# A change to a kernel

A Trainium2 kernel in raw Bass. Each change is traced through the code before it is run; then its result is given, and at the end why.

## The inputs

From the reference program:

~~~python
kernel_name = 'mk_xattn_ffn_d1_seqx_r2_e5b600'
~~~

The reference program's inputs, by name, type and shape:

~~~text
x: float32 [16, 224, 512]
ctx_768: float32 [16, 750, 384]
mask_BxS2_bk0: bool [16, 750]
L0_xattn_W_q: float32 [512, 512]
L0_xattn_W_k: float32 [384, 512]
L0_xattn_W_v: float32 [384, 512]
L0_xattn_W_o: float32 [512, 512]
L0_xattn_b_o: float32 [512]
L0_ffn_Wr: float32 [512, 8]
L0_ffn_W1: float32 [8, 512, 2048]
L0_ffn_W2: float32 [8, 2048, 512]
~~~

## The kernel

This version passes the check below. Parts that the changes do not touch are left out, as marked.

~~~python
from contextlib import ExitStack
import concourse.bass as bass
from concourse import mybir
F32 = mybir.dt.float32
F32R = mybir.dt.float32r
I32 = mybir.dt.int32
U32 = mybir.dt.uint32
U8 = mybir.dt.uint8
ALU = mybir.AluOpType
ACT = mybir.ActivationFunctionType
AX = mybir.AxisListType
B, S, D = 16, 224, 512
SK, DC = 750, 384
# ... lines 14 to 19 left out
KC = 125
NKEY = 2 * KC
DCH, CCH = D // 128, DC // 128
# ... lines 23 to 28 left out
CAPT = (CAP + 127) // 128
BLK = 3
# ... lines 31 to 34 left out
def f32(ap):
    return ap.bitcast(F32)
def wait_unless_first(engine, sem, value):
    if not isinstance(value, int) or value > 0:
        engine.wait_ge(sem, value)
def held(engine, passed, sem, value):
    engine.wait_ge(sem, value)
    engine.sem_inc(passed, 1)
def preamble(nc, T, A):
    with ExitStack() as ctx:
# ... lines 45 to 47 left out
        sem = lambda n: ctx.enter_context(nc.semaphore(n))
        b_in, mask_in, cleared, ident_done = sem("b_in"), sem("mask_in"), sem("cleared"), sem("ident_done")
        flag_step, flag_sum, filled = sem("flag_step"), sem("flag_sum"), sem("filled")
# ... lines 51 to 59 left out
        def _(pool):
            pool.memset(T["ident"][:], 0.0).then_inc(cleared, 1)
# ... lines 62 to 68 left out
        def _(dve):
# ... lines 70 to 72 left out
            nc.vector.tensor_reduce(m01[:, 0:1], mrow[:, 0:SK - NKEY], AX.X, ALU.max).then_inc(flag_step, 1)
            nc.vector.tensor_reduce(m01[:, 1:2], mrow[:, SK - NKEY:SK], AX.X, ALU.max).then_inc(flag_step, 1)
# ... lines 75 to 97 left out
PARTS = {"wv": (0, CCH), "wq": (CCH, DCH), "wk": (CCH + DCH, CCH), "wo": (2 * CCH + DCH, DCH)}
# ... lines 99 to 140 left out
def attention_short(nc, T, A):
    with ExitStack() as ctx:
        def sb(name, shape, dt=F32):
            return ctx.enter_context(nc.sbuf_tensor(name, shape, dt))
        def psum(name):
            return ctx.enter_context(nc.psum_tensor(name, [128, 512], F32))
        def sem(name):
            return ctx.enter_context(nc.semaphore(name))
# ... lines 149 to 152 left out
        xT = [sb(f"xT_{k}", [128, DCH, TP * R], F32R) for k in ("hi", "lo")]
# ... lines 154 to 171 left out
        m_in, xr_in = sem("m_in"), sem("xr_in")
        x2_out, xn2_out = sem("x2_out"), sem("xn2_out")
        proj_mm, proj_hi, proj_done = sem("proj_mm"), sem("proj_hi"), sem("proj_done")
        s_mm, masked, exped, recip, normed = sem("s_mm"), sem("masked"), sem("exped"), sem("recip"), sem("normed")
        t_mm, pt_hi, pt_lo = sem("t_mm"), sem("pt_hi"), sem("pt_lo")
        o_mm, o_hi, o_lo = sem("o_mm"), sem("o_hi"), sem("o_lo")
        st1_done, var1, eps1, rs1_done, xn_done = sem("st1_done"), sem("var1"), sem("eps1"), sem("rs1_done"), sem("xn_done")
        st2_done, var2, eps2, rs2_done, xn2_done = sem("st2_done"), sem("var2"), sem("eps2"), sem("rs2_done"), sem("xn2_done")
        biased, lg_copied, lg_t, mbias, zeros = sem("biased"), sem("lg_copied"), sem("lg_t"), sem("mbias"), sem("zeros")
        passed = sem("passed")
        w_in, w_hi, w_lo = [sem(f"w_in{i}") for i in range(NS)], sem("w_hi_done"), sem("w_lo_done")
        rows = lambda ap, p, t=TP: ap.rearrange("(q t r) d -> q r t d", t=t, r=R)[bass.ds(p, 1)].rearrange("o r t d -> (o r) t d")
# ... lines 184 to 202 left out
        def _(sp):
# ... lines 204 to 206 left out
            def iteration(p, nxt):
                sp.dma_start(xr[:], rows(A["x"], p)).then_inc(xr_in, 16)
# ... lines 209 to 216 left out
                sp.dma_start(rows(A["out"][0:NTOK, :], p), xr[:]).then_inc(x2_out, 16)
                sp.wait_ge(xn2_done, TP * p + TP)
                sp.dma_start(rows(A["xn2"], p), xn2[:]).then_inc(xn2_out, 16)
# ... lines 220 to 222 left out
            for name, (at, n) in PARTS.items():
                for c in range(at, at + n):
                    if c >= NS:
                        sp.wait_ge(w_lo, c - NS + 1)
                    sp.dma_start(ring_slots[c % NS], A[name][(c - at) * 128:(c - at + 1) * 128, :]).then_inc(w_in[c % NS], 16)
# ... lines 228 to 232 left out
        def _(pool):
            def rstd(n, var_sem, mv, rs, e_sem, out_sem, cols):
                pool.wait_ge(var_sem, n)
                nc.gpsimd.tensor_tensor(rs, mv, T["eps"][0:R, 0:cols], ALU.add).then_inc(e_sem, 1)
# ... lines 237 to 240 left out
            def iteration(p, nxt):
                pool.wait_ge(xr_in, 16 * p + 16)
                for t in range(TP):
                    nc.gpsimd.tensor_tensor(xr[:, t, :], xr[:, t, :], T["bias"][:], ALU.add).then_inc(biased, 1)
                for u in range(NU):
                    pool.wait_ge(exped, NU * p + u + 1)
                    nc.gpsimd.tensor_tensor(rsum[:, u % 4, :], ssum[:, u % 4, :], T["minus_one"][0:R, :], ALU.pow).then_inc(recip, 1)
                    pool.wait_ge(recip, NU * p + u + 1)
                    nc.gpsimd.tensor_tensor(P[:, u % 4], P[:, u % 4], rsum[:, u % 4, :].unsqueeze(2).to_broadcast([R, 2, NKEY]),
                                            ALU.mult).then_inc(normed, 1)
# ... lines 251 to 263 left out
        def _(act):
            def split_hi(p, nxt, kind, i):
                act.wait_ge(proj_mm, ring(p, nxt, kind, i) + 1)
                src = bank(p, nxt, kind, i)
                if kind == "fx":
                    nc.scalar.activation(xT[0][:, i, :], src[:, 0:TP * R], ACT.Copy).then_inc(proj_hi, 1)
                elif kind == "fc":
                    nc.scalar.activation(cT[0][:, i, :], src[:, 0:TP * KC], ACT.Copy).then_inc(proj_hi, 1)
                elif kind == "v":
                    nc.scalar.activation(v_sb[0][:, i, :, 0:64], v_half(src, 0), ACT.Copy)
                    nc.scalar.activation(v_sb[0][:, i, :, 128:192], v_half(src, 1), ACT.Copy).then_inc(proj_hi, 1)
                elif kind == "q":
                    nc.scalar.activation(qz[0][0][0:64, i % 2, :], src[0:64, 0:TP * R], ACT.Copy)
                    nc.scalar.activation(qz[1][0][64:128, i % 2, :], src[64:128, 0:TP * R], ACT.Copy).then_inc(proj_hi, 1)
                else:
                    nc.scalar.activation(kT[0][:, i % 2, :], src[:, 0:TP * KC], ACT.Copy).then_inc(proj_hi, 1)
            def iteration(p, nxt):
                for kind, i in split_steps(nxt):
                    if kind in SPLIT:
                        split_hi(p, nxt, kind, i)
                    elif kind == "s":
# ... lines 285 to 289 left out
                        e.then_inc(exped, 1)
                    elif kind == "t":
                        act.wait_ge(t_mm, NU * p + i + 1)
                        nc.scalar.activation(pT[0][:, i % 2, :], psT[i % 2][0:KC, 0:2 * S], ACT.Copy).then_inc(pt_hi, 1)
                    elif kind == "o" and i % 2:
                        j, hp, b = i // 2, i // 4, (i // 2) % 2
                        act.wait_ge(o_mm, NU // 2 * p + j + 1)
                        nc.scalar.activation(oT[0][:, hp, b * S:(b + 1) * S], psO[j % 2][:, 0:S], ACT.Copy).then_inc(o_hi, 1)
            def split_weight(name):
                at, n = PARTS[name]
                for c in range(at, at + n):
                    act.wait_ge(w_in[c % NS], 16 * (c // NS + 1))
                    nc.scalar.activation(T["w_hi"][:, c, :], ring_slots[c % NS], ACT.Copy).then_inc(w_hi, 1)
# ... lines 303 to 314 left out
        def _(dve):
            def split_lo(p, nxt, kind, i):
# ... lines 317 to 330 left out
                nc.vector.tensor_tensor(o, a, f32(h), ALU.subtract).then_inc(proj_done, 1)
# ... lines 332 to 349 left out
            def mask_bias(n):
                dve.wait_ge(m_in, 32 * n)
                nc.vector.tensor_scalar(mb[:], m_sb[:], 1.0, BIG, ALU.subtract, ALU.mult).then_inc(mbias, 1)
                dve.wait_ge(mbias, n)
            def tail_stats(p, nxt, t):
# ... lines 355 to 357 left out
                nc.vector.tensor_tensor(xr[:, t, :], bank(p, nxt, "wo", t)[0:R, :], xr[:, t, :], ALU.add).then_inc(proj_done, 1)
# ... lines 359 to 362 left out
            def tail_apply(p, t):
                dve.wait_ge(rs2_done, TP * p + t + 1)
                nc.vector.tensor_scalar(xn2[:, t, :], xr[:, t, :], mv2[:, t, 0:1], rs2[:, t:t + 1],
                                        ALU.subtract, ALU.mult).then_inc(xn2_done, 1)
            def iteration(p, nxt):
                for kind, i in steps(nxt):
# ... lines 369 to 388 left out
                    elif kind == "t":
                        dve.wait_ge(pt_hi, NU * p + i + 1)
                        nc.vector.tensor_tensor(pT[1][:, i % 2, :], psT[i % 2][0:KC, 0:2 * S], f32(pT[0][:, i % 2, :]),
                                                ALU.subtract).then_inc(pt_lo, 1)
                    elif kind == "o" and i % 2:
                        j, hp, b = i // 2, i // 4, (i // 2) % 2
                        dve.wait_ge(o_hi, NU // 2 * p + j + 1)
                        nc.vector.tensor_tensor(oT[1][:, hp, b * S:(b + 1) * S], psO[j % 2][:, 0:S],
                                                f32(oT[0][:, hp, b * S:(b + 1) * S]), ALU.subtract).then_inc(o_lo, 1)
# ... lines 398 to 423 left out
            def split_weight(name):
                at, n = PARTS[name]
                for c in range(at, at + n):
                    dve.wait_ge(w_hi, c + 1)
                    nc.vector.tensor_tensor(T["w_lo"][:, c, :], ring_slots[c % NS], f32(T["w_hi"][:, c, :]),
                                            ALU.subtract).then_inc(w_lo, 1)
# ... lines 430 to 439 left out
        def _(pe):
            ident = T["ident"]
# ... lines 442 to 447 left out
            def w(name):
                at, n = PARTS[name]
                return [T["w_hi"][:, at:at + n, :], T["w_lo"][:, at:at + n, :]]
            wq, wk, wv, wo = w("wq"), w("wk"), w("wv"), w("wo")
            def proj(p, nxt, kind, i, n):
                at = ring(p, nxt, kind, i)
                out = bank(p, nxt, kind, i)
                if (p is not None or at >= 2) and (kind, i) not in (("tt", 0), ("tt", 1)):
                    last = {("q", 0): ("wo", TP - 1), ("k", 0): ("v", 1), ("tt", 2): ("tt", 0),
                            ("tt", 3): ("tt", 1)}.get((kind, i)) if p is not None else None
                    pe.wait_ge(proj_done, ring(p, nxt, *last) + 1 if last else at - 1)
# ... lines 459 to 496 left out
            def iteration(p, nxt):
                for kind, i in steps(nxt):
                    hp, b, h = i // 4, (i // 2) % 2, i % 2
                    if kind == "s":
# ... lines 501 to 507 left out
                        for it in range(2):
                            at = b * S + it * R
# ... lines 510 to 552 left out
def attention_general(nc, T, A):
    with ExitStack() as ctx:
        def sb(name, shape, dt=F32):
            return ctx.enter_context(nc.sbuf_tensor(f"g_{name}", shape, dt))
        def sem(name):
            return ctx.enter_context(nc.semaphore(f"g_{name}"))
        NK, HALF = SK // KC, SK // 2
# ... lines 560 to 564 left out
        xT, cT = sb("xT", [128, DCH, 2 * R]), sb("cT", [128, CCH, SK])
# ... lines 566 to 570 left out
        w_in, x_in, c_in, m_in, xr_in, out_done, xn2_out = (sem("w_in"), sem("x_in"), sem("c_in"), sem("m_in"), sem("xr_in"),
                                                            sem("out_done"), sem("xn2_out"))
        made, taken, step, masked, exped, normed = sem("made"), sem("taken"), sem("step"), sem("masked"), sem("exped"), sem("normed")
        passed = sem("passed")
        var, eps, rs_done, xn_done, x2_done, xn2_done = (sem("var"), sem("eps"), sem("rs_done"), sem("xn_done"), sem("x2_done"),
                                                         sem("xn2_done"))
# ... lines 577 to 580 left out
        def _(sp):
            sp.wait_ge(T["x_in"], 16)
            sp.wait_ge(T["c_in"], 32)
            for name, (at, n) in PARTS.items():
                sp.dma_start(w[:, at:at + n, :], A[name].rearrange("(c p) n -> p c n", p=128)).then_inc(w_in, 16)
            clear_dump_rows(sp, T, A)
            with sp.Fori(0, B) as b:
                rows = lambda ap: ap.rearrange("(q t r) d -> q r t d", t=2, r=R)[bass.ds(b, 1)].rearrange("o r t d -> (o r) t d")
                sp.wait_ge(taken, 1 + TAKEN * b)
                sp.dma_start(x_sb[:], rows(A["x"])).then_inc(x_in, 16)
                sp.dma_start(xr[:], rows(A["x"])).then_inc(xr_in, 16)
                sp.dma_start(c_sb[:], A["ctx"].rearrange("q (c r) d -> q r c d", r=KC)[bass.ds(b, 1)]
                             .rearrange("o r c d -> (o r) c d")).then_inc(c_in, 16)
                sp.dma_start(m_sb[:], A["mask"][bass.ds(b, 1), :].partition_broadcast(R)).then_inc(m_in, 16)
                sp.wait_ge(x2_done, 2 * b + 2)
                sp.dma_start(rows(A["out"][0:NTOK, :]), xr[:]).then_inc(out_done, 16)
                sp.wait_ge(xn2_done, 2 * b + 2)
                sp.dma_start(rows(A["xn2"]), xn2[:]).then_inc(xn2_out, 16)
# ... lines 599 to 601 left out
        def _(pool):
            def rstd(n, cols, v, r):
                pool.wait_ge(var, n)
                nc.gpsimd.tensor_tensor(r, v, T["eps"][0:R, 0:cols], ALU.add).then_inc(eps, 1)
# ... lines 606 to 612 left out
        def _(act):
            with act.Fori(0, B) as b:
                for i in range(2 * H):
                    act.wait_ge(masked, 2 * H * b + i + 1)
                    nc.scalar.activation(P[:], P[:], ACT.Exp, bias=nmin[:, 2:3], scale=-1.0, accum_out=ssum[:, 0:1]).then_inc(exped, 1)
        @block.vector
        def _(dve):
            dve.sem_inc(taken, 1)
            with dve.Fori(0, B) as b:
                done = [0]
                def then(ins):
                    done[0] += 1
                    ins.then_inc(step, 1)
# ... lines 626 to 634 left out
                for it in range(2):
                    nc.vector.tensor_scalar(x_sb[:, it, :], x_sb[:, it, :], mv[:, it, 0:1], rs[:, it:it + 1],
                                            ALU.subtract, ALU.mult).then_inc(xn_done, 1)
# ... lines 638 to 640 left out
                for n, (kind, i, it) in enumerate(ORDER):
# ... lines 642 to 657 left out
                    elif kind == "s":
# ... lines 659 to 664 left out
                        dve.wait_ge(exped, 2 * H * b + 2 * i + it + 1)
                        nc.vector.reciprocal(ssum[:, 1:2], ssum[:, 0:1]).then_inc(normed, 1)
# ... lines 667 to 676 left out
                    elif kind == "wo":
                        nc.vector.tensor_tensor(xr[:, it, :], ps[0][0:R, :], xr[:, it, :], ALU.add).then_inc(x2_done, 1)
# ... lines 679 to 682 left out
                        nc.vector.tensor_scalar(xn2[:, it, :], xr[:, it, :], mv[:, it, 0:1], rs[:, it:it + 1],
                                                ALU.subtract, ALU.mult).then_inc(xn2_done, 1)
# ... lines 685 to 687 left out
                        last = nc.vector.tensor_copy(T["logits"][:, :, bass.ds(2 * b + it, 1)].rearrange("p e o -> p (e o)"),
                                                     ps[0][0:R, 0:E])
# ... lines 690 to 693 left out
        def _(pe):
            ident = T["ident"]
# ... lines 696 to 700 left out
            with pe.Fori(0, B) as b:
                for n, (kind, i, it) in enumerate(ORDER):
# ... lines 703 to 710 left out
                    elif kind == "cT":
                        pe.wait_ge(c_in, 16 * b + 16)
                        for j in range(NK):
                            at = j % (NK // 2) * KC
# ... lines 715 to 727 left out
                    elif kind == "pT":
                        for j in range(NK):
                            at = j % (NK // 2) * R
# ... lines 731 to 742 left out
def over_experts(ap):
    return ap.rearrange("p e t -> p t e")
def each_expert(ap):
    return ap.unsqueeze(1).to_broadcast([R, E, NT])
# ... lines 747 to 750 left out
PIECES = 4
WPAIRS = FCH // 2
EARLY = 2
# ... lines 754 to 760 left out
def load_pair(sp, T, A, e, pair):
    w = A["w1"][bass.ds(e, 1)].rearrange("o (c p) f -> p (o c) f", p=128)
    sp.dma_start(T["stage"][:, pair % 2, 0:2, :].rearrange("p j (c f) -> p (j c) f", c=2),
                 w[:, :, pair * 256:(pair + 1) * 256]).then_inc(T["w_in"][pair % 2], 16)
    w = A["w2"][bass.ds(e, 1)].rearrange("o (c p) n -> p (o c) n", p=128)
    sp.dma_start(T["stage"][:, pair % 2, 2:4, :], w[:, 2 * pair:2 * pair + 2, :]).then_inc(T["w_in"][pair % 2], 16)
def split_pair_hi(act, nc, T, e, pair, j):
    act.wait_ge(T["w_in"][pair % 2], 32 * (WPAIRS // 2 * e + pair // 2 + 1))
    nc.scalar.activation(piece(T, 0, pair, j), staged(T, pair, j), ACT.Copy).then_inc(T["w_hi_done"], 1)
def split_pair_lo(engine, T, e, pair, j):
    engine.wait_ge(T["w_hi_done"], PIECES * (WPAIRS * e + pair) + j + 1)
    engine.tensor_tensor(piece(T, 1, pair, j), staged(T, pair, j), f32(piece(T, 0, pair, j)), ALU.subtract).then_inc(T["w_lo_done"], 1)
def select(dve, nc, T, W, then):
    rank, red, eq, sel = W["rank"], W["red"], W["eq"], W["sel"]
    src = T["logits"]
    for k in range(2):
# ... lines 777 to 781 left out
        if k == 0:
            then(nc.vector.scalar_tensor_tensor(out=flat(W["rest"][:]), in0=flat(sel[:, 0]), scalar=-BIG, in1=flat(T["logits"][:]),
                                                op0=ALU.mult, op1=ALU.add))
            src = W["rest"]
def gates(dve, nc, T, then, shifted, exped):
    z, red = T["z"], T["gate_red"]
    then(nc.vector.tensor_reduce(red[:, 0, :], over_experts(T["logits"][:]), AX.X, ALU.max))
    nc.vector.tensor_tensor(z, T["logits"][:], each_expert(red[:, 0, :]), ALU.subtract).then_inc(shifted, 1)
    dve.wait_ge(exped, 1)
    then(nc.vector.tensor_reduce(red[:, 1, :], over_experts(z), AX.X, ALU.add))
    then(nc.vector.reciprocal(red[:, 2, :], red[:, 1, :]))
    then(nc.vector.tensor_tensor(T["gate"], z, each_expert(red[:, 2, :]), ALU.mult))
    then(nc.vector.tensor_tensor(T["gate"], T["gate"], T["has"], ALU.mult))
def exponentials(act, nc, T, shifted, exped):
    act.wait_ge(shifted, 1)
    nc.scalar.activation(T["z"], T["z"], ACT.Exp).then_inc(exped, 1)
def ranks_before(dve, nc, T, then, marks):
    before = T["before"]
    then(nc.vector.tensor_tensor_scan(flat(before[:]), flat(T["not_first"][:]), flat(T["keep"][:]), 0.0, ALU.mult, ALU.add))
    nc.vector.tensor_tensor(before[:], before[:], T["keep"][:], ALU.subtract).then_inc(marks, 1)
# ... lines 802 to 804 left out
    nc.tensor.matmul(pos, T["after"][:], flat(T["keep"][:]), start=True, stop=False)
    nc.tensor.matmul(pos, T["ones_m"][:], flat(T["before"][:]), start=False, stop=True).then_inc(placed, 1)
def router(nc, T, A):
    with ExitStack() as ctx:
        def sb(name, shape, dt=F32):
            return ctx.enter_context(nc.sbuf_tensor(name, shape, dt))
        def sem(name):
            return ctx.enter_context(nc.semaphore(name))
        W = {"rank": sb("rank", [R, E, NT]), "rest": sb("rest", [R, E, NT]), "eq": sb("eq", [R, E, NT]),
             "sel": sb("sel", [R, 2, E, NT]), "red": sb("red", [R, 3, NT])}
# ... lines 815 to 819 left out
        iotas, consts, step, counted, counts = sem("iotas"), sem("consts"), sem("step"), sem("counted"), sem("counts")
        marks, placed = sem("marks"), sem("placed")
        block = ctx.enter_context(nc.Block())
        @block.sync
        def _(sp):
            for pair in range(EARLY):
                load_pair(sp, T, A, 0, pair)
# ... lines 827 to 842 left out
        def _(dve):
            done = [0]
            def then(ins):
                done[0] += 1
                ins.then_inc(step, 1)
# ... lines 848 to 851 left out
            then(nc.vector.tensor_tensor(T["has"][:], W["sel"][:, 0], W["sel"][:, 1], ALU.add))
            nc.vector.tensor_reduce(cnt[:], T["has"][:], AX.X, ALU.add).then_inc(counts, 1)
            then(nc.vector.tensor_copy(T["keep"][:], T["has"][:]))
# ... lines 855 to 857 left out
            then(nc.vector.tensor_reduce(over[:, 0:1], ps[0:1, 0:E], AX.X, ALU.max))
# ... lines 859 to 868 left out
            then(nc.vector.tensor_copy(T["ids"][:], id_i[:]))
        @block.scalar
        def _(act):
            for pair in range(EARLY):
                for j in range(PIECES):
                    split_pair_hi(act, nc, T, 0, pair, j)
# ... lines 875 to 881 left out
def threshold(nc, T):
    with ExitStack() as ctx:
        def sb(name, shape, dt=F32):
            return ctx.enter_context(nc.sbuf_tensor(name, shape, dt))
        def sem(name):
            return ctx.enter_context(nc.semaphore(name))
        low, cand, bit, add_i = sb("low", [R, E], I32), sb("cand", [R, E], I32), sb("bit", [R, E], I32), sb("add_i", [R, E], I32)
        take, cnt, quota = sb("take", [R, E]), sb("tcnt", [R, E]), sb("quota", [R, E])
        ge, above, tie, before = sb("ge", [R, E, NT]), sb("above", [R, E, NT]), sb("tie", [R, E, NT]), sb("before_t", [R, E, NT])
        ps = ctx.enter_context(nc.psum_tensor("th_ps", [128, 512], F32))
        step, part, counted, ranked = sem("th_step"), sem("th_part"), sem("th_counted"), sem("th_ranked")
        gate_step, shifted, exped, marks, placed = sem("th_gate"), sem("th_shifted"), sem("th_exped"), sem("th_marks"), sem("th_placed")
        BITS = 30
        SETUP, PER = 2, 7
        block = ctx.enter_context(nc.Block())
        @block.vector
        def _(dve):
            def then(ins, at):
                ins.then_inc(step, 1)
                dve.wait_ge(step, at)
            gated = [0]
            def then_gate(ins):
                gated[0] += 1
                ins.then_inc(gate_step, 1)
                dve.wait_ge(gate_step, gated[0])
            gates(dve, nc, T, then_gate, shifted, exped)
            then(nc.vector.memset(low[:], 0), 1)
            then(nc.vector.memset(bit[:], 1 << (BITS - 1)), 2)
            with dve.Fori(0, BITS) as i:
                at = SETUP + PER * i
                then(nc.vector.tensor_tensor(cand[:], low[:], bit[:], ALU.bitwise_or), at + 1)
                then(nc.vector.tensor_tensor(ge[:], T["gate"][:], each_token(cand[:].bitcast(F32)), ALU.is_ge), at + 2)
                then(nc.vector.tensor_tensor(ge[:], ge[:], T["has"][:], ALU.mult), at + 3)
                nc.vector.tensor_reduce(cnt[:], ge[:], AX.X, ALU.add).then_inc(part, 1)
                dve.wait_ge(counted, i + 1)
                then(nc.vector.tensor_scalar(take[:], ps[0:R, 0:E], float(CAP) - 0.5, None, ALU.is_gt), at + 4)
                then(nc.vector.tensor_tensor(add_i[:], take[:], bit[:], ALU.mult), at + 5)
                then(nc.vector.tensor_tensor(low[:], low[:], add_i[:], ALU.bitwise_or), at + 6)
                then(nc.vector.tensor_scalar(bit[:], bit[:], 1, None, ALU.logical_shift_right), at + 7)
            n = SETUP + PER * BITS
            least = each_token(low[:].bitcast(F32))
            then(nc.vector.tensor_tensor(above[:], T["gate"][:], least, ALU.is_gt), n + 1)
            then(nc.vector.tensor_tensor(above[:], above[:], T["has"][:], ALU.mult), n + 2)
            then(nc.vector.tensor_tensor(tie[:], T["gate"][:], least, ALU.is_equal), n + 3)
            then(nc.vector.tensor_tensor(tie[:], tie[:], T["has"][:], ALU.mult), n + 4)
            nc.vector.tensor_reduce(cnt[:], above[:], AX.X, ALU.add).then_inc(part, 1)
            dve.wait_ge(counted, BITS + 1)
            then(nc.vector.tensor_scalar(quota[:], ps[0:R, 0:E], -1.0, float(CAP), ALU.mult, ALU.add), n + 5)
            then(nc.vector.tensor_tensor_scan(flat(before[:]), flat(T["not_first"][:]), flat(tie[:]), 0.0, ALU.mult, ALU.add), n + 6)
            nc.vector.tensor_tensor(before[:], before[:], tie[:], ALU.subtract).then_inc(part, 1)
            dve.wait_ge(ranked, 1)
            then(nc.vector.tensor_tensor(ge[:], ps[0:R, 0:E * NT].rearrange("p (e t) -> p e t", e=E), each_token(quota[:]), ALU.is_lt), n + 7)
            then(nc.vector.tensor_tensor(tie[:], tie[:], ge[:], ALU.mult), n + 8)
            then(nc.vector.tensor_tensor(T["keep"][:], above[:], tie[:], ALU.add), n + 9)
            ranks_before(dve, nc, T, then_gate, marks)
# ... lines 937 to 943 left out
            nc.tensor.matmul(ps[0:R, 0:E * NT], T["after"][:], flat(tie[:]), start=True, stop=False)
# ... lines 945 to 950 left out
        def _(act):
            exponentials(act, nc, T, shifted, exped)
            act.wait_ge(placed, 1)
        @block.sync
        def _(sp):
            sp.wait_ge(placed, 1)
TILES = ((0, 1, 8), (2, 3, 7), (4, 5, 6))
NBLOCKS = E * NBLK
GROUP = 4
# ... lines 960 to 965 stand in the diff
def experts(nc, T, A):
    with ExitStack() as ctx:
        def sb(name, shape, dt=F32):
            return ctx.enter_context(nc.sbuf_tensor(name, shape, dt))
        def psum(name):
            return ctx.enter_context(nc.psum_tensor(name, [128, 512], F32))
        def sem(name):
            return ctx.enter_context(nc.semaphore(name))
        w1, w2 = T["w1"], T["w2"]
        xg, ys = T["xg"], T["ys"]
        xT = [[sb(f"xgT{i}_{k}", [128, DCH, BLK * 128], F32R) for k in ("hi", "lo")] for i in range(2)]
        hT = [sb(f"hT_{k}", [128, 2, BLK * 128], F32R) for k in ("hi", "lo")]
        onehot, moves = sb("onehot", [R, 2, GROUP, 128], F32R), sb("moves", [R, NT, CAPT, 4], F32R)
        eq_t, early_ids = sb("eq_t", [R, NT, EVEN]), sb("early_ids", [R, NT, EVEN], F32R)
        slot, gsum = sb("slot", [128, CAPT, 4]), sb("gsum", [128, 3, CAPT])
        gid = [sb(f"gid{i}", [128, CAPT], I32) for i in range(2)]
        sid = [sb(f"sid{i}", [128, CAPT], I32) for i in range(2)]
# ... lines 983 to 988 stand in the diff
        prep, gated, shifted, exped, early_done = sem("prep"), sem("gated"), sem("shifted"), sem("exped"), sem("early_done")
        eq_done, moves_done, onehot_done, slot_mm, slot_step, ids_ready = (
            sem("eq_done"), sem("moves_done"), sem("onehot_done"), sem("slot_mm"), sem("slot_step"), sem("ids_ready"))
        cleared = sem("y_cleared")
        block = ctx.enter_context(nc.Block())
        def cols(k):
            return sum(tile_rows(k, t) for t in range(BLK))
        def refresh(n, f):
            e, k = divmod(n, NBLK)
            if n == 0:
                return (0, EARLY + f // 2, 2 * (f % 2)) if f < 2 * (WPAIRS - EARLY) else None
            if k == NBLK - 1 and f >= 2 and e + 1 < E:
                return e + 1, (f - 2) // 2, 2 * (f % 2)
# ... lines 1002 to 1007 stand in the diff
        def _(sp):
            for e in range(E):
                for pair in range(EARLY if e == 0 else 0, WPAIRS):
                    sp.wait_ge(T["w_lo_done"], PIECES * (WPAIRS * e + pair - 1))
                    load_pair(sp, T, A, e, pair)
            sp.wait_ge(scattered, 16 * CAPT * E)
        @block.gpsimd
        def _(pool):
            def gather(n):
                e, k = divmod(n, NBLK)
# ... lines 1018 to 1029 stand in the diff
                    m, c = tile_rows(k, t), TILES[k][t]
                    pool.wait_ge(y_done, BLK * n + t + 1)
                    nc.gpsimd.indirect_dma_start(
                        out=A["out"], out_offset=bass.IndirectOffsetOnAxis(ap=sid[e % 2][0:m, c:c + 1].bitcast(U32), axis=0),
                        in_=ys[0:m, t, :], in_offset=None, compute_op=ALU.add).then_inc(scattered, 16)
            gather(0)
            gather(1)
            for n in range(NBLOCKS):
                if n + 2 < NBLOCKS:
                    gather(n + 2)
                scatter(n)
        @block.scalar
# ... lines 1042 to 1057 stand in the diff
                    r = refresh(n, f)
                    if r:
                        if n and r[2]:
                            act.wait_ge(y_mm, FCH * n + f - 1)
                        for j in (r[2], r[2] + 1):
                            split_pair_hi(act, nc, T, r[0], r[1], j)
        @block.vector
# ... lines 1065 to 1071 stand in the diff
                if e:
                    dve.wait_ge(moves_done, e)
                nc.vector.tensor_tensor(eq_t[:], T["iota_t"][:].unsqueeze(1).to_broadcast([R, NT, EVEN]),
                                        T["slot_tile"][:, e, :].unsqueeze(2).to_broadcast([R, NT, EVEN]),
                                        ALU.is_equal).then_inc(eq_done, 1)
            def slot_moves(e):
                if e:
                    dve.wait_ge(eq_done, e + 1)
                    dve.wait_ge(slot_mm, GROUPS * (e + 1))
                nc.vector.tensor_tensor(moves[:], eq_t[:, :, 0:CAPT].unsqueeze(3).to_broadcast([R, NT, CAPT, 4]),
                                        T["vals"][:, e, :, :].unsqueeze(2).to_broadcast([R, NT, CAPT, 4]),
                                        ALU.mult).then_inc(moves_done, 1)
            def slot_onehot(e, table, q):
                if GROUPS * table + q >= 2:
                    dve.wait_ge(slot_mm, GROUPS * table + q - 1)
                nc.vector.tensor_tensor(onehot[:, q % 2], T["iota"][:].unsqueeze(1).to_broadcast([R, GROUP, 128]),
                                        T["slot_row"][:, e, q * GROUP:(q + 1) * GROUP].unsqueeze(2).to_broadcast([R, GROUP, 128]),
                                        ALU.is_equal).then_inc(onehot_done, 1)
            def early_slots():
                slot_tiles(0)
                dve.wait_ge(eq_done, 1)
                nc.vector.tensor_tensor(early_ids[:], eq_t[:], T["ids"][:].unsqueeze(2).to_broadcast([R, NT, EVEN]),
                                        ALU.mult).then_inc(early_done, 1)
                for q in range(GROUPS):
                    slot_onehot(0, 0, q)
                dve.wait_ge(slot_mm, GROUPS)
                nc.vector.tensor_copy(gid[0][:], psI[:, 0:CAPT]).then_inc(ids_ready, 1)
            def slot_ids(e):
                def then(ins, at):
                    ins.then_inc(slot_step, 1)
                    dve.wait_ge(slot_step, SLOT_STEPS * e + at)
                dve.wait_ge(slot_mm, GROUPS * (e + 2))
# ... lines 1104 to 1106 left out
                if e:
                    nc.vector.tensor_copy(gid[e % 2][:], slot[:, :, 0]).then_inc(ids_ready, 1)
                nc.vector.tensor_tensor(gate[e % 2][:], slot[:, :, 1], slot[:, :, 2], ALU.add)
                then(nc.vector.tensor_tensor(gsum[:, 0, :], slot[:, :, 3], T["dump"][:], ALU.mult), 2)
                then(nc.vector.tensor_tensor(gsum[:, 1, :], T["dump"][:], gsum[:, 0, :], ALU.subtract), 3)
                then(nc.vector.tensor_tensor(gsum[:, 2, :], gsum[:, 1, :], slot[:, :, 0], ALU.add), 4)
                nc.vector.tensor_copy(sid[e % 2][:], gsum[:, 2, :])
            def y_out(n):
                e, k = divmod(n, NBLK)
                dve.wait_ge(y_mm, FCH * (n + 1))
                if n:
                    dve.wait_ge(scattered, 16 * BLK * n)
# ... lines 1119 to 1132 stand in the diff
                ready[0] += 1
                ins.then_inc(prep, 1)
                dve.wait_ge(prep, ready[0])
            pos = psI[0:R, 0:E * NT].rearrange("p (e t) -> p e t", e=E)
            then(nc.vector.scalar_tensor_tensor(out=T["slot_tile"][:], in0=pos, scalar=1.0, in1=T["keep"][:], op0=ALU.add, op1=ALU.mult))
            then(nc.vector.tensor_scalar(T["pos_i"], T["slot_tile"][:], -1.0, None, ALU.add))
            then(nc.vector.tensor_scalar(T["row_i"], T["pos_i"], 127, None, ALU.bitwise_and))
            then(nc.vector.tensor_copy(T["slot_row"][:], T["row_i"]))
# ... lines 1141 to 1165 stand in the diff
                    m = cols(k)
                    dve.wait_ge(h_hi, FCH * n + f + 1)
                    nc.vector.scalar_tensor_tensor(out=hT[1][:, f % 2, 0:m], in0=psH[f % 2][:, 0:m], scalar=0.0,
                                                   in1=f32(hT[0][:, f % 2, 0:m]), op0=ALU.max, op1=ALU.subtract).then_inc(h_lo, 1)
                    if f == 0 and n:
                        y_out(n - 1)
                    c = turned(n, f)
                    if c is not None:
                        split_x(n + 1, c)
                    r = refresh(n, f)
                    if r:
# ... lines 1177 to 1182 stand in the diff
            y_out(NBLOCKS - 1)
        @block.tensor
        def _(pe):
            def product(out, stationary, moving, chunks, first, last):
                for c in chunks:
                    for j, (a, b) in enumerate(((0, 0), (0, 1), (1, 0))):
                        mm = nc.tensor.matmul(out, stationary(a, c), moving(b, c), start=first and c == chunks[0] and j == 0,
                                              stop=last and c == chunks[-1] and j == 2, skip_group_check=True)
                return mm
# ... lines 1192 to 1211 stand in the diff
                    pe.wait_ge(h_lo, FCH * n + f - 1)
                product(psH[f % 2][:, 0:m], lambda a, c: w1[a][:, c, f * 128:(f + 1) * 128], lambda b, c: xT[n % 2][b][:, c, 0:m],
                        range(DCH), True, True).then_inc(h_mm, 1)
            def output(n, f, tiles):
                pe.wait_ge(h_lo, FCH * n + f + 1)
                for t in range(tiles):
                    m = tile_rows(n % NBLK, t)
                    if f == 0 and n:
                        pe.wait_ge(y_done, BLK * (n - 1) + t + 1)
                    mm = product(psY[t][0:m, :], lambda a, c: hT[a][:, f % 2, t * 128:t * 128 + m], lambda b, c: w2[b][:, f, :],
                                 range(1), f == 0, f == FCH - 1)
                mm.then_inc(y_mm, 1)
            def early_product(q):
# ... lines 1225 to 1227 left out
                for t in range(GROUP):
                    mm = nc.tensor.matmul(psI[:, 0:EVEN], onehot[:, q % 2, t, :], early_ids[:, q * GROUP + t, :],
                                          start=q == 0 and t == 0, stop=q == GROUPS - 1 and t == GROUP - 1, skip_group_check=True)
                mm.then_inc(slot_mm, 1)
            def slot_product(e, q):
                pe.wait_ge(onehot_done, GROUPS * (e + 1) + q + 1)
                if q == 0:
                    pe.wait_ge(moves_done, e + 1)
                    pe.wait_ge(ids_ready, e + 1 if e == 0 else e)
                for t in range(GROUP):
                    mm = nc.tensor.matmul(psI[:, 0:CAPT * 4], onehot[:, q % 2, t, :],
                                          moves[:, q * GROUP + t].rearrange("p a v -> p (a v)"),
                                          start=q == 0 and t == 0, stop=q == GROUPS - 1 and t == GROUP - 1, skip_group_check=True)
                mm.then_inc(slot_mm, 1)
            def steps_from_one(n, tiles):
                e, k = divmod(n, NBLK)
                for f in range(1, FCH):
                    hidden(n, f, tiles)
# ... lines 1246 to 1253 stand in the diff
            def more(n):
                return nc.values_load(T["more"][0:1, n:n + 1], engines=(mybir.EngineType.PE,), min_val=0,
# ... lines 1256 to 1263 stand in the diff
            for n in range(NBLOCKS):
                with pe.If(full == 1):
                    steps_from_one(n, BLK)
                with pe.Else():
                    steps_from_one(n, BLK - 1)
                if n + 1 < NBLOCKS:
                    hidden(n + 1, 0, BLK)
                    full = more(n + 1)
                output(n, FCH - 1, BLK)
def persistent(nc, ctx):
    sb = lambda name, shape, dt=F32: ctx.enter_context(nc.sbuf_tensor(name, shape, dt))
    return {
        "ident": sb("ident", [128, 128]), "ones": sb("ones", [128, 1]), "mhalf": sb("mhalf", [128, TP]), "eps": sb("eps", [128, TP]),
        "minus_one": sb("minus_one", [128, 2]),
        "flag": sb("flag", [1, 1], I32), "logits": sb("logits", [R, E, NT]),
    }
def routing(nc, ctx):
    sb = lambda name, shape, dt=F32: ctx.enter_context(nc.sbuf_tensor(name, shape, dt))
    xg, ys = sb("xg", [128, BLK, D]), sb("ys", [128, BLK, D])
    table = lambda of, i: of[0:R, i // 2, i % 2 * E * NT:(i % 2 + 1) * E * NT].rearrange("p (e t) -> p e t", e=E)
    return {
        "xg": xg, "ys": ys,
        "keep": table(xg, 0), "not_first": table(xg, 1), "before": table(xg, 2),
        "pos_i": table(xg, 3).bitcast(I32), "row_i": table(xg, 4).bitcast(I32),
        "gate": table(ys, 0), "has": table(ys, 1), "z": table(ys, 2), "gate_hi": table(ys, 3).bitcast(F32R),
        "gate_red": ys[0:R, 2, 0:3 * NT].rearrange("p (k t) -> p k t", k=3),
        "vals": sb("vals", [R, E, NT, 4]), "slot_tile": sb("slot_tile", [R, E, NT]), "slot_row": sb("slot_row", [R, E, NT]),
        "ones_m": sb("ones_m", [R, R]), "after": sb("after", [R, R]), "iota": sb("iota", [R, 128]),
        "iota_t": sb("iota_t", [R, CAPT + 1]), "dump": sb("dump", [128, CAPT]), "ids": sb("ids", [R, NT]),
        "more": sb("more", [1, E * NBLK], I32),
        "psI": ctx.enter_context(nc.psum_tensor("psI", [128, 512], F32)),
    }
def expert_weights(nc, T, ctx):
    T["w1"] = [ctx.enter_context(nc.sbuf_tensor(f"w1_{k}", [128, DCH, F], F32R)) for k in ("hi", "lo")]
    T["w2"] = [ctx.enter_context(nc.sbuf_tensor(f"w2_{k}", [128, FCH, D], F32R)) for k in ("hi", "lo")]
    T["stage"] = ctx.enter_context(nc.sbuf_tensor("stage", [128, 2, PIECES, 512], F32))
# ... lines 1300 to 1303 left out
def build(nc, x, ctx, mask, wq, wk, wv, wo, bo, wr, w1, w2, out):
# ... lines 1305 to 1307 left out
    with ExitStack() as stack:
        T = persistent(nc, stack)
        T["dump_cleared"] = stack.enter_context(nc.semaphore("dump_cleared"))
        with ExitStack() as att:
            sb = lambda name, shape, dt=F32: att.enter_context(nc.sbuf_tensor(name, shape, dt))
            T["w_hi"], T["w_lo"] = sb("w_hi", [128, WCH, D], F32R), sb("w_lo", [128, WCH, D], F32R)
            T["bias"], T["wr"] = sb("bias", [R, D]), sb("wr", [128, DCH, E])
# ... lines 1315 to 1347 left out
~~~

## The check

Each version is built for the chip and then run in the instruction-level simulator with its race detector on. The run must end, and the outputs must be finite and agree with the reference within bounds. A version can fail by a data race, a semaphore race, a deadlock, NaN or inf, wrong values, a read of memory that it has not written, or a refusal by the build. The simulator fills memory that was never written with NaN and refuses most reads of bytes that still belong to an earlier tile.

## Change 1, to the kernel above

~~~diff
--- before.py
+++ after.py
@@ -960,6 +960,7 @@
 GROUPS = NT // GROUP
 SLOT_STEPS = 4
 EVEN = CAPT + 1
+FIRST_TABLE = 3
 TURN_AT = 8
 def tile_rows(k, t):
     return min(128, CAP - TILES[k][t] * 128)
@@ -983,6 +984,7 @@
         gate = [sb(f"slot_gate{i}", [128, CAPT]) for i in range(2)]
         psY, psH, psX, psI = [psum(f"psY{i}") for i in range(BLK)], [psum("psH0"), psum("psH1")], [psum("psX0"), psum("psX1")], T["psI"]
         gathered, scattered = sem("gathered"), sem("scattered")
+        first_in = [sem(f"first_in{t}") for t in range(BLK)]
         x_mm, x_hi, x_lo = sem("x_mm"), sem("x_hi"), sem("x_lo")
         h_mm, h_hi, h_lo = sem("h_mm"), sem("h_hi"), sem("h_lo")
         y_mm, y_done = sem("y_mm"), sem("y_done")
@@ -1002,6 +1004,8 @@
             if k == 0 and f < 2:
                 return e, WPAIRS - 1, 2 * f
             return None
+        def turned_rows(t, rows):
+            return psX[t % 2][:, 0:DCH * 128].rearrange("p (c r) -> p c r", c=DCH)[:, :, 0:rows]
         def turned(n, f):
             return f - TURN_AT if n + 1 < NBLOCKS and 0 <= f - TURN_AT < DCH else None
         @block.sync
@@ -1018,12 +1022,12 @@
                 if k == 0:
                     pool.wait_ge(ids_ready, e + 1)
                 if n:
-                    pool.wait_ge(x_mm, DCH * n)
+                    pool.wait_ge(x_mm, BLK + DCH * (n - 1))
                 for t in range(BLK):
                     m, c = tile_rows(k, t), TILES[k][t]
                     nc.gpsimd.indirect_dma_start(
                         out=xg[0:m, t, :], out_offset=None, in_=A["xn2"],
-                        in_offset=bass.IndirectOffsetOnAxis(ap=gid[e % 2][0:m, c:c + 1].bitcast(U32), axis=0)).then_inc(gathered, 16)
+                        in_offset=bass.IndirectOffsetOnAxis(ap=gid[e % 2][0:m, c:c + 1].bitcast(U32), axis=0)).then_inc(gathered if n else first_in[t], 16)
             def scatter(n):
                 e, k = divmod(n, NBLK)
                 for t in range(BLK):
@@ -1042,16 +1046,19 @@
         def _(act):
             def split_x(n, c):
                 m = cols(n % NBLK)
-                act.wait_ge(x_mm, DCH * n + c + 1)
+                act.wait_ge(x_mm, BLK + DCH * (n - 1) + c + 1)
                 nc.scalar.activation(xT[n % 2][0][:, c, 0:m], psX[c % 2][:, 0:m], ACT.Copy).then_inc(x_hi, 1)
-            exponentials(act, nc, T, shifted, exped)
-            for c in range(DCH):
-                split_x(0, c)
+            for t in range(BLK):
+                rows = tile_rows(0, t)
+                act.wait_ge(x_mm, t + 1)
+                nc.scalar.activation(xT[0][0][:, :, t * 128:t * 128 + rows], turned_rows(t, rows), ACT.Copy).then_inc(x_hi, 1)
             for n in range(NBLOCKS):
                 m = cols(n % NBLK)
                 for f in range(FCH):
                     act.wait_ge(h_mm, FCH * n + f + 1)
                     nc.scalar.activation(hT[0][:, f % 2, 0:m], psH[f % 2][:, 0:m], ACT.Relu).then_inc(h_hi, 1)
+                    if n == 0 and f == 1:
+                        exponentials(act, nc, T, shifted, exped)
                     c = turned(n, f)
                     if c is not None:
                         split_x(n + 1, c)
@@ -1065,7 +1072,7 @@
         def _(dve):
             def split_x(n, c):
                 m = cols(n % NBLK)
-                dve.wait_ge(x_hi, DCH * n + c + 1)
+                dve.wait_ge(x_hi, BLK + DCH * (n - 1) + c + 1)
                 nc.vector.tensor_tensor(xT[n % 2][1][:, c, 0:m], psX[c % 2][:, 0:m], f32(xT[n % 2][0][:, c, 0:m]),
                                         ALU.subtract).then_inc(x_lo, 1)
             def slot_tiles(e):
@@ -1119,14 +1126,42 @@
                 for t in range(BLK):
                     m, c = tile_rows(k, t), TILES[k][t]
                     nc.vector.tensor_scalar(ys[0:m, t, :], psY[t][0:m, :], gate[e % 2][0:m, c:c + 1], None, ALU.mult).then_inc(y_done, 1)
+            def first_gates(f):
+                z, red, gate_of, vals = T["z"], T["gate_red"], T["gate"], T["vals"]
+                if f == 0:
+                    nc.vector.tensor_reduce(red[:, 0, :], over_experts(T["logits"][:]), AX.X, ALU.max).then_inc(gated, 1)
+                    dve.wait_ge(gated, 1)
+                    nc.vector.tensor_tensor(z, T["logits"][:], each_expert(red[:, 0, :]), ALU.subtract).then_inc(shifted, 1)
+                if f == 1:
+                    dve.wait_ge(exped, 1)
+                    nc.vector.tensor_reduce(red[:, 1, :], over_experts(z), AX.X, ALU.add).then_inc(gated, 1)
+                    dve.wait_ge(gated, 2)
+                    nc.vector.reciprocal(red[:, 2, :], red[:, 1, :]).then_inc(gated, 1)
+                if f == 2:
+                    dve.wait_ge(gated, 3)
+                    nc.vector.tensor_tensor(gate_of, z, each_expert(red[:, 2, :]), ALU.mult).then_inc(gated, 1)
+                    nc.vector.tensor_copy(vals[:, :, :, 0], each_expert(T["ids"][:]))
+                if f == 3:
+                    dve.wait_ge(gated, 4)
+                    nc.vector.tensor_tensor(gate_of, gate_of, T["has"], ALU.mult).then_inc(gated, 1)
+                    nc.vector.memset(vals[:, :, :, 3], 1.0)
+                if f == 4:
+                    dve.wait_ge(gated, 5)
+                    nc.vector.tensor_copy(T["gate_hi"], gate_of).then_inc(gated, 1)
+                    dve.wait_ge(gated, 6)
+                    nc.vector.tensor_copy(vals[:, :, :, 1], f32(T["gate_hi"]))
+                    nc.vector.tensor_tensor(vals[:, :, :, 2], gate_of, f32(T["gate_hi"]), ALU.subtract).then_inc(gated, 1)
             def next_slots(e, f):
-                if f == 1 and e:
+                at = f - (FIRST_TABLE if e == 0 else 0)
+                if at == 1 and e:
                     slot_tiles(e)
-                if f == 2:
+                if at == 2:
+                    if e == 0:
+                        dve.wait_ge(gated, 7)
                     slot_moves(e)
-                if 3 <= f < 3 + GROUPS:
-                    slot_onehot(e, e + 1, f - 3)
-                if f == 3 + GROUPS + 2:
+                if 3 <= at < 3 + GROUPS:
+                    slot_onehot(e, e + 1, at - 3)
+                if at == 3 + GROUPS + 1:
                     slot_ids(e)
             ready = [0]
             def then(ins):
@@ -1141,25 +1176,17 @@
             then(nc.vector.scalar_tensor_tensor(out=flat(T["slot_tile"][:]), in0=flat(T["slot_tile"][:]), scalar=-1.0,
                                                 in1=flat(T["slot_row"][:]), op0=ALU.add, op1=ALU.subtract))
             early_slots()
+            for pair in range(EARLY):
+                for j in range(PIECES):
+                    split_pair_lo(nc.vector, T, 0, pair, j)
             for bank in (*psH, psY[BLK - 1]):
                 s = nc.vector.memset(bank[:], 0.0)
             s.then_inc(cleared, 1)
-            gate_steps = [0]
-            def then_gate(ins):
-                gate_steps[0] += 1
-                ins.then_inc(gated, 1)
-                dve.wait_ge(gated, gate_steps[0])
-            gates(dve, nc, T, then_gate, shifted, exped)
-            then_gate(nc.vector.tensor_copy(T["gate_hi"], T["gate"]))
-            nc.vector.tensor_copy(T["vals"][:, :, :, 0], each_expert(T["ids"][:]))
-            nc.vector.tensor_copy(T["vals"][:, :, :, 1], f32(T["gate_hi"]))
-            nc.vector.tensor_tensor(T["vals"][:, :, :, 2], T["gate"], f32(T["gate_hi"]), ALU.subtract)
-            then_gate(nc.vector.memset(T["vals"][:, :, :, 3], 1.0))
-            for pair in range(EARLY):
-                for j in range(PIECES):
-                    split_pair_lo(nc.vector, T, 0, pair, j)
-            for c in range(DCH):
-                split_x(0, c)
+            for t in range(BLK):
+                rows = tile_rows(0, t)
+                dve.wait_ge(x_hi, t + 1)
+                nc.vector.tensor_tensor(xT[0][1][:, :, t * 128:t * 128 + rows], turned_rows(t, rows),
+                                        f32(xT[0][0][:, :, t * 128:t * 128 + rows]), ALU.subtract).then_inc(x_lo, 1)
             for n in range(NBLOCKS):
                 e, k = divmod(n, NBLK)
                 for f in range(FCH):
@@ -1177,6 +1204,7 @@
                         for j in (r[2], r[2] + 1):
                             split_pair_lo(nc.vector, T, r[0], r[1], j)
                     if n == 0:
+                        first_gates(f)
                         next_slots(0, f)
                     if k == 1 and e + 1 < E:
                         next_slots(e + 1, f)
@@ -1192,20 +1220,27 @@
             def turn(n, c):
                 k = n % NBLK
                 if c == 0:
-                    pe.wait_ge(gathered, 16 * BLK * (n + 1))
-                if DCH * n + c >= 2:
-                    pe.wait_ge(x_lo, DCH * n + c - 1)
+                    pe.wait_ge(gathered, 16 * BLK * n)
+                pe.wait_ge(x_lo, BLK + DCH * (n - 1) + (c - 1 if n > 1 else max(c - 1, 0)))
                 at = 0
                 for t in range(BLK):
                     m = tile_rows(k, t)
                     mm = nc.tensor.transpose(psX[c % 2][:, at:at + m], xg[0:m, t, c * 128:(c + 1) * 128], T["ident"][0:m, 0:m])
                     at += m
                 mm.then_inc(x_mm, 1)
+            def turn_first(t):
+                m = tile_rows(0, t)
+                pe.wait_ge(first_in[t], 16)
+                if t == BLK - 1:
+                    pe.wait_ge(x_lo, 1)
+                for c in range(DCH):
+                    mm = nc.tensor.transpose(psX[t % 2][:, c * 128:c * 128 + m], xg[0:m, t, c * 128:(c + 1) * 128], T["ident"][0:m, 0:m])
+                mm.then_inc(x_mm, 1)
             def hidden(n, f, tiles):
                 e, k = divmod(n, NBLK)
                 m = cols(k) if tiles == BLK else tiles * 128
                 if f == 0:
-                    pe.wait_ge(x_lo, DCH * (n + 1))
+                    pe.wait_ge(x_lo, BLK + DCH * n)
                 if k == 0 and f % 2 == 0:
                     pe.wait_ge(T["w_lo_done"], PIECES * (WPAIRS * e + f // 2 + 1))
                 if FCH * n + f >= 2:
@@ -1246,8 +1281,8 @@
                     c = turned(n, f)
                     if c is not None:
                         turn(n + 1, c)
-                    if n == 0 and 4 <= f < 4 + GROUPS:
-                        slot_product(0, f - 4)
+                    if n == 0 and 4 <= f - FIRST_TABLE < 4 + GROUPS:
+                        slot_product(0, f - FIRST_TABLE - 4)
                     if k == 1 and e + 1 < E and 4 <= f < 4 + GROUPS:
                         slot_product(e + 1, f - 4)
                     output(n, f - 1, tiles)
@@ -1256,8 +1291,8 @@
                                       max_val=1, skip_runtime_bounds_check_because="it is a comparison's result")
             for q in range(GROUPS):
                 early_product(q)
-            for c in range(DCH):
-                turn(0, c)
+            for t in range(BLK):
+                turn_first(t)
             pe.wait_ge(cleared, 1)
             hidden(0, 0, BLK)
             full = more(0)
~~~

### Trace

1. Hunks, in order.
 - `FIRST_TABLE = 3` is added.
 - Three `first_in` semaphores are added, one per tile.
 - `turned_rows` views a `psX` bank as four 128-column chunks.
 - `gather` changes its `x_mm` wait, and block 0 signals `first_in[t]`.
 - ACT splits block 0 per tile and runs `exponentials` at n=0, f=1.
 - DVE `split_x` counts shift from DCH to BLK for block 0.
 - `first_gates` spreads the gate arithmetic over f=0..4; `next_slots` shifts by three for expert 0, and `slot_ids` moves to `at == 12`.
 - The DVE prologue drops the gates and splits weights before the memset, then splits tiles.
 - PE gains `turn_first`; the `turn`, `hidden` and `slot_product` counts shift.

2. Sizes. BLK=3 and DCH=4. NT and R are defined in unseen lines, as are GROUPS' resulting value and FCH. `CAP` is in (1024, 1152] because CAPT is 9 (TILES names tile 8), so tiles 0 and 1 have 128 rows and tile 8 has `CAP - 1024`. B·S = 3584 tokens; with R = 112 (half of S, matching `rows` with t=2), NT=32 and GROUPS=8. The old `slot_ids(0)` sat at f=13, and it had to run, since `y_out` needs `gate[0]`. The count `WPAIRS // 2 * e + pair // 2 + 1` only works for even WPAIRS. So FCH is a multiple of four, at least 16.

3. Does the later `slot_ids(0)` still happen? It runs at f = 3+12 = 15, which exists for FCH ≥ 16. Its result `gate[0]` is first read in `y_out(0)`, issued at n=1, f=0. The `then` waits on `slot_step` between them cover the `gate` write, as DVE is an in-order queue and `gate` is issued before the awaited instructions. `sid[0]` is issued before the `y_done` increments that `scatter(0)` awaits.

4. First gather. `gather(0)` waits `ids_ready` 1 and fills `xg[0:m, t, :]`, each DMA on its own semaphore. `turn_first(t)` waits `first_in[t]` at 16, the full count, which the Trainium skill's DMA page says is the only value meaning all data landed. Only rows 0:m are read. `gather(1)` waits `x_mm` ≥ 3+0 = 3: all three `turn_first` calls are finished with `xg`. `gather(2)` waits 7, the end of `turn(1, 3)`.

5. Shared `gathered`: `turn(1,0)` waits 48, from `gather(1)`'s three DMAs. `gather(2)` is issued only after `x_mm` 7, which follows that wait, so its increments cannot fill the count. Block n gives 48n; the last is 48(NBLOCKS-1), matching the number of non-first gathers.

6. Bank use of `psX`. t=0 and t=2 use bank 0, t=1 uses bank 1. Before t=2, `pe.wait_ge(x_lo, 1)` shows that DVE has read bank 0, and DVE had waited `x_hi` 1, so ACT has as well. For `turn(1,c)` the `x_lo` waits are 3, 3, 4, 5: c=0 needs t=2 done (3), c=1 needs t=1 done (2, covered), c=2 needs c=0 done (4), c=3 needs c=1 done (5). For n=2: 6, 7, 8, 9; c=0 needs the earlier c=2, which is the sixth. All match. The final block follows the same formula.

7. Layout of block 0. Chunk c is at columns `c * 128` up to `+m`, at most 512 fp32, one bank. The read takes `[:, :, 0:rows]`, so unwritten columns of tile 8 stay unread. Destination `t * 128` equals the former running offset, since tiles 0 and 1 are full. Four transposes in one bank only overwrite, which the Trainium skill's PSUM page says is safe. DVE has one PSUM input and one SBUF input.

8. Totals. `x_mm`, `x_hi` and `x_lo` each reach 3 for block 0, then gain 4 per block. `hidden(0,0)` waits `x_lo` 3; `hidden(1,0)` waits 7. `split_x(1,0)` waits `x_mm` 4. Consistent.

9. Aliasing: `gate`, `has`, `z`, `gate_hi` and `gate_red` lie in `ys`; could `ys` be overwritten while the delayed gates run? Its only later writer is `y_out` on DVE, first at n=1, f=0, while `first_gates` ends at n=0, f=4, and `gated` 7 is awaited at f=5. The tables in `xg`, which `gather(0)` overwrites, are not named by `first_gates`; it takes `logits`, `ids` and `has`.

10. Gate chain. f=0: max, wait 1, then `z` with `shifted`. ACT at f=1 waits `shifted` 1 and raises `exped`. DVE f=1 waits `exped`, sums, waits 2, reciprocal makes 3. f=2 waits 3, product makes 4, `vals` column 0 is written. f=3 waits 4, `has` product makes 5, column 3 is set. f=4 waits 5, `gate_hi` makes 6, waits, then columns 1 and 2 make 7. At f=5, `dve.wait_ge(gated, 7)` precedes `slot_moves(0)`; the other three columns were issued on DVE before the instruction that raises 7. Each same-engine dependency thus has a wait.

11. Can ACT and DVE block each other at f=1? DVE's `split_pair_lo` there precedes `first_gates(1)` and needs ACT's `split_pair_hi`, which follows `exponentials`. That needs only `shifted` from DVE f=0. No loop. At the start, DVE's early weight splits need `w_hi_done` from the router's ACT, already issued; SP's pair 2 needs `w_lo_done` 4.

12. Slot pipeline, expert 0. DVE makes onehot q at f=6+q and waits `slot_mm` 8+q-1 for q≥2 (also trivially 7 and 8 for q=0, 1). PE runs product q at f=7+q. Middle trip q=4: DVE at f=10 waits 11, product 2, at PE f=9. PE at f=11 waits `onehot_done` 13, made at f=10. DVE f=10 needs only `hidden(0,10)`, issued by PE step 10. Last: product 7 at f=14, `slot_ids` at f=15 waits 16. No cycle.

13. Reuse of `psI` by `slot_product(1,0)` at n=1, f=4: `ids_ready` 1 is stale there, since `slot_ids(0)` does not raise it. The closing wait is `moves_done` 2: `slot_moves(1)` at n=1, f=2 comes after `slot_ids(0)`, whose later `slot_step` waits cover its copy. For later experts, `slot_ids` at f=12 follows product 7 at PE f=11, so it is satisfiable. `slot_ids(e)` overwrites `sid[e % 2]`; `y_out` at that block's f=0 awaited all scatters up to two blocks back, which covers expert e-2.

14. Moved memset: `cleared` still precedes `hidden(0,0)`. PE touches only `psI` and `psX` earlier, so no bank is shared.

15. Nothing found fails. The riskiest new access is the delayed read of `vals` by `slot_moves(0)`, closed by `dve.wait_ge(gated, 7)`; next is `psX[0]` reuse at t=2, closed by `pe.wait_ge(x_lo, 1)`. The unseen values of FCH and GROUPS leave some doubt. The forecast is a pass.

Verdict before the run: it passes the check (chance of passing: 86 in 100).

### Result

The version passed the check. It also gave the right result on a Trainium2 chip.

## Why change 1 passed

A near version deadlocked:

~~~text
DeadlockException: Deadlock detected!
simulate(): machine quiescent with 64 timeline(s) still parked — deadlock:
  core 0 I-10355: parked on SemWait { wait: SyncWait { sync_type: semaphore, id: 201, ant_name: Some("h_lo"), wait_mode: sem_ge_imm, wait_value: Some(2), wait_reg: None }, receive_overhead_ns: 29 }
  core 0 I-10373: pa
~~~

From that version to this one:

~~~diff
--- before.py
+++ after.py
@@ -1058,5 +1058,5 @@
                     act.wait_ge(h_mm, FCH * n + f + 1)
                     nc.scalar.activation(hT[0][:, f % 2, 0:m], psH[f % 2][:, 0:m], ACT.Relu).then_inc(h_hi, 1)
-                    if n == 0 and f == 0:
+                    if n == 0 and f == 1:
                         exponentials(act, nc, T, shifted, exped)
                     c = turned(n, f)
@@ -1222,5 +1222,5 @@
                 if c == 0:
                     pe.wait_ge(gathered, 16 * BLK * n)
-                pe.wait_ge(x_lo, BLK + DCH * (n - 1) + c - 1)
+                pe.wait_ge(x_lo, BLK + DCH * (n - 1) + (c - 1 if n > 1 else max(c - 1, 0)))
                 at = 0
                 for t in range(BLK):
~~~

The riskiest place is where ACT enters `exponentials` during block 0. Its wait, `act.wait_ge(shifted, 1)`, is met by `first_gates(0)`, which DVE reaches only after its `split_pair_lo` for f=0. That split needs `w_hi_done` 9, since the early pairs give 8, and ACT's `split_pair_hi` for f=0 supplies it.

With `if n == 0 and f == 1:`, ACT issues the f=0 splits first. DVE passes and raises `shifted`, and ACT's wait at f=1 is satisfiable. DVE's `exped` wait at f=1 comes after a split that ACT issues right after `exponentials`. So no cycle remains.

The near version had `f == 0`. ACT sat in `exponentials` ahead of its splits, DVE waited for `w_hi_done` 9, and `shifted` was never raised. `h_lo` stopped at 1. The printed wait on `h_lo` 2 is likely PE in `output(0, 1)`, downstream of the cycle. The message breaks off before naming ACT's or DVE's wait, but the code forces them.

The `turn` edit does not explain the deadlock. At n=1, c=0 it raises the wait from 2 to 3, and `hidden(0,0)` had already waited for `x_lo` 3 on PE. That edit alone was not run. The rule, that two in-order queues must not each wait for an instruction behind the other's wait, comes from the code.

The trace in hindsight. Step 11 decided it: "which follows `exponentials`. That needs only `shifted` from DVE f=0". It leaves unsaid that DVE f=0 itself needs ACT's f=0 splits, which ACT has issued by then. One sentence in step 12 is too strong: "DVE f=10 needs only `hidden(0,10)`" leaves out `split_x(1, 2)`, which DVE runs at f=10 before `next_slots` and which needs `turn(1, 2)` through ACT. PE issues that turn in its own step 10, before the product there, so the conclusion of no cycle stands. Recounted: `x_lo` waits 3, 3, 4, 5 then 6, 7, 8, 9; `x_mm` 3 and 7; `gathered` 48; `gated` up to 7; `slot_mm` 11 and 16; `onehot_done` 13. Step 2 inferred R, NT, GROUPS and FCH from printed uses, and step 13 rests in part on the left-out lines of `slot_ids`. The pass settles that f=15 is reached and that the moved prologue ends. The chip run gave right results too.

To carry over. When a wait is moved into a loop shared by two in-order engines, place it against every other handshake of the same trip: here ACT's wait for `shifted` must follow the splits that DVE needs before it can raise `shifted`.
